# A change to a kernel

A Trainium2 kernel in raw Bass. Each change is traced through the code before it is run; then its result is given, and at the end why.

## The inputs

From the reference program:

~~~python
kernel_name = 'mk_xattn_ffn_d4_seqx_r8_f945d0'
~~~

The reference program's inputs, by name, type and shape:

~~~text
x: float32 [32, 128, 128]
ctx_768: float32 [32, 128, 96]
L0_xattn_Wv: float32 [64, 128]
L0_xattn_bv: float32 [64]
L0_xattn_Wt: float32 [64, 96]
L0_xattn_bt: float32 [64]
L0_ffn_router_w: float32 [8, 128]
L0_ffn_actor_w1: float32 [50, 128]
L0_ffn_actor_b1: float32 [50]
L0_ffn_actor_w2: float32 [6, 50]
L0_ffn_actor_b2: float32 [6]
L0_ffn_gate_w: float32 [8, 336, 128]
L0_ffn_up_w: float32 [8, 336, 128]
L0_ffn_down_w: float32 [8, 128, 336]
L1_xattn_Wq: float32 [128, 128]
L1_xattn_bq: float32 [128]
L1_xattn_Wk: float32 [96, 128]
L1_xattn_bk: float32 [128]
L1_xattn_Wv: float32 [96, 128]
L1_xattn_bv: float32 [128]
L1_ffn_Wr: float32 [128, 8]
L1_ffn_W1: float32 [8, 128, 512]
L1_ffn_W2: float32 [8, 512, 128]
L2_xattn_Wq: float32 [128, 128]
L2_xattn_bq: float32 [128]
L2_xattn_Wk: float32 [96, 128]
L2_xattn_bk: float32 [128]
L2_xattn_Wv: float32 [96, 128]
L2_xattn_bv: float32 [128]
L2_xattn_Wo: float32 [128, 128]
L2_xattn_bo: float32 [128]
L2_ffn_gate_W: float32 [8, 128]
L2_ffn_w1_e: float32 [8, 128, 512]
L2_ffn_w3_e: float32 [8, 128, 512]
L2_ffn_w2_e: float32 [8, 512, 128]
L2_ffn_w1_s: float32 [8, 128, 64]
L2_ffn_w3_s: float32 [8, 128, 64]
L2_ffn_w2_s: float32 [8, 64, 128]
L3_xattn_Wq: float32 [128, 128]
L3_xattn_bq: float32 [128]
L3_xattn_Wk: float32 [128, 96]
L3_xattn_bk: float32 [128]
L3_xattn_Wv: float32 [128, 96]
L3_xattn_bv: float32 [128]
L3_xattn_Wo: float32 [128, 128]
L3_xattn_bo: float32 [128]
L3_ffn_Wr: float32 [128, 8]
L3_ffn_br: float32 [8]
L3_ffn_W1: float32 [8, 128, 256]
L3_ffn_b1: float32 [8, 256]
L3_ffn_W2: float32 [8, 256, 128]
L3_ffn_b2: float32 [8, 128]
~~~

## The kernel

This version passes the check below. Parts that the changes do not touch are left out, as marked.

~~~python
from contextlib import ExitStack
import concourse.bass as bass
from concourse import mybir
ALU = mybir.AluOpType
ACT = mybir.ActivationFunctionType
AX = mybir.AxisListType
F32 = mybir.dt.float32
U32 = mybir.dt.uint32
P = 128
GROUPS = 8
T = 4
N = T * P
C = 96
EXPERTS = 8
LAYERS = 4
HEADS, HD = 16, 8
QUADS = T * 4
HID0 = 64
ACTOR, MAX_K = 50, 6
# ... lines 20 to 35 stand in the diff
ROUNDS = [(1, 0, 4), (1, 4, 4), (2, 0, 4), (2, 4, 4), (3, 0, 2), (3, 2, 2), (3, 4, 2), (3, 6, 1), (3, 7, 1)]
LIST_OF = [0, 1, 2, 0, 1, 2, 1, 0, 2]
MAX_TILES = 40
LIST = STEPS * N
ROWS_D = EXPERTS * LIST + MAX_TILES * P
RING = 8
HIDDEN = {1: 512, 2: 512, 3: 256}
# ... lines 43 to 54 left out
TILES = [tile for segment in SEGMENTS for tile in segment]
# ... lines 56 to 62 left out
SPAN = {1: (-9, 24), 2: (24, 42), 3: (42, 56), 4: (57, 74), 5: (74, 88), 6: (89, 104), 7: (105, 120), 8: (121, 132),
# ... lines 64 to 76 left out
    def __init__(self, sem, per, credit=0, units=LAYERS + 1, reps=GROUPS):
        self.sem, self.credit = sem, credit
        self.per = [per] * units if isinstance(per, int) else list(per) + [0] * (units - len(per))
        self.base = [reps * sum(self.per[:L]) for L in range(units)]
    def at(self, layer, g, k):
        return g * self.per[layer] + (self.base[layer] + self.credit + k)
def build(nc, d, out):
    with ExitStack() as ctx:
        def sb(name, shape):
            return ctx.enter_context(nc.sbuf_tensor(name, shape, F32))
        def bank(name):
            return ctx.enter_context(nc.psum_tensor(name, [P, N], F32))
        def semaphore(name):
            return ctx.enter_context(nc.semaphore(name))
        signals = []
        def signal(name, per, credit=0, **counted):
            s = Signal(semaphore(name), per, credit, **counted)
            signals.append(s)
            return s
        x = sb("x", [P, GROUPS, T, P])
        const = sb("const", [P, 2 * P + 4 + 64 + MAX_K + 8 + 16 + MAX_TILES])
        ident = const[:, 0:P]
        head_mask = const[:, P:P + 4]
        before = const[:, P + 4:P + 68].rearrange("p (e j) -> p e j", j=EXPERTS)
# ... lines 101 to 106 left out
        ones = sb("ones", [P, P])
        half = sb("half", [P, 16])
# ... lines 109 to 115 stand in the diff
        wt0 = sb("wt0", [C + 1, HID0])
# ... lines 117 to 138 left out
        x2T = sb("x2T", [P, 4, N])
# ... lines 140 to 158 left out
        own = front[:, 3 * N:5 * N]
        def gating(name, at, shape):
            wide = shape[1:]
# ... lines 162 to 165 left out
            if len(wide) == 3:
# ... lines 167 to 171 left out
        dl = gating("dl", 544, [P, T, EXPERTS])
        ex = gating("ex", 576, [P, T, EXPERTS])
        rank = gating("rank", 608, [P, T, EXPERTS])
        wsel = gating("wsel", 640, [P, T, EXPERTS])
# ... lines 176 to 182 stand in the diff
        amax = sb("amax", [P, T])
# ... lines 184 to 212 left out
        hid = sb("hid", [P, HRING, N])
# ... lines 214 to 219 stand in the diff
        w_ring += [w[:, RING * P:RING * P + WIDTH[2]] for w in (wg_flat, wu_flat)]
        w_ring += [wd_flat[:, k * WIDTH[2]:(k + 1) * WIDTH[2]] for k in range(2)]
        xsT = sb("xsT", [P, 2, P])
        yg = [ytmp, x2T[:, 0:2, :].rearrange("p s (t d) -> p s t d", t=T), x2T[:, 2:4, :].rearrange("p s (t d) -> p s t d", t=T)]
        hT = hid[:, 0:2, :]
        lists = [nc.dram_tensor(f"list{k}", (ROWS_D, P), F32).ap() for k in range(3)]
        wts = {L: nc.dram_tensor(f"wt{L}", (4 * P + EXPERTS * P, WIDTH[L]), F32).ap() for L in (1, 2, 3)}
        up = [bank(f"up{i}") for i in range(BANKS)]
        Y = bank("Y")
        A, B, D = bank("A"), bank("B"), bank("D")
        Y4 = Y[:, :].rearrange("p (t d) -> p t d", t=T)
        A4 = A[:, :].rearrange("p (t d) -> p t d", t=T)
        B4 = B[:, :].rearrange("p (t d) -> p t d", t=T)
        D4 = D[:, :].rearrange("p (t d) -> p t d", t=T)
        G, U, X = up[0:3]
# ... lines 235 to 244 left out
        YT = Y[:, 0:P]
# ... lines 246 to 252 left out
        rest_loaded = semaphore("rest_loaded")
        consts = semaphore("consts")
        alone = semaphore("alone")
# ... lines 256 to 258 left out
        def two_signals(name, per, credit=0):
            per = [per] * LAYERS if isinstance(per, int) else per
            return [signal(f"{name}0", per[:1], credit), signal(f"{name}1", [0] + per[1:], credit)]
# ... lines 262 to 264 left out
        def norm_signals(name, per=1, credit=0):
# ... lines 266 to 293 left out
        resid = two_signals("resid", 1)
        logits = two_signals("logits", 1)
        lg_done = two_signals("lg_done", 1)
        rank_pool = two_signals("rank_pool", 2)
        compared = two_signals("compared", 1)
        gstep = two_signals("gstep", [12, 5, 5, 5])
        dl_done = two_signals("dl_done", 1)
        ex_done = two_signals("ex_done", 1)
        gates_done = two_signals("gates_done", 1)
        act1_psum = signal("act1_psum", [1, 0, 0, 0])
# ... lines 304 to 306 left out
        act2_psum = signal("act2_psum", [1, 0, 0, 0])
# ... lines 308 to 318 stand in the diff
        pos_done = signal("pos_done", [0, 1, 1, 1])
        scattered = signal("scattered", [0, 16 * 2 * T, 16 * 2 * T, 16 * 2 * T])
        gathered = [signal(f"gathered{s}", [0, 0, 16 * T, 16 * T]) for s in range(2)]
        gathered_last = [[semaphore(f"gathered_last{b}_{s}") for s in range(2)] for b in range(YRING)]
# ... lines 323 to 332 left out
        y_stored = [semaphore(f"y_stored{r}") for r in range(RING)]
# ... lines 334 to 355 stand in the diff
            return [(inside(n - DEPTH), inside(n), inside(n - 1)) for n in range(a, b + DEPTH)]
        def dealt(k, i):
# ... lines 358 to 360 left out
            s0, s1 = SPAN[k]
            return s0 + i * (s1 - s0) // len(turns_of(k))
# ... lines 363 to 409 left out
        def _(sp):
            for s in signals:
                if s.credit:
                    sp.sem_inc(s.sem, s.credit)
# ... lines 414 to 423 left out
            for dst, name in ((ab2[:, :], "ab2"), (bo[:, :, :], "bo"), (br3[:, :], "br3")):
# ... lines 425 to 431 stand in the diff
                if g:
# ... lines 433 to 438 left out
            def clear(k, a, b):
                rows = lists[k].rearrange("(p r a) d -> p r (a d)", p=P, a=T)
                for j in range(a, b):
                    sp.dma_start(rows[:, j * CLEARED:(j + 1) * CLEARED, :],
                                 zeros.unsqueeze(1).to_broadcast([P, CLEARED, N])).then_inc(zeroed[k], 16)
            def trip(g):
# ... lines 445 to 449 left out
                if 1 <= g < GROUPS:
# ... lines 451 to 455 left out
                if g == GROUPS - 1:
                    for k, name in enumerate(PARTS[2]):
# ... lines 458 to 464 stand in the diff
                        transfers(turns)
            def relay(g):
                for L in {1: [1], 3: [2], 5: [3]}.get(g, []):
                    n = HIDDEN[L] // P
                    by_row = wts[L].rearrange("(e p) w -> p e w", p=P)
                    for e0, e1 in ((0, EXPERTS), (EXPERTS, EXPERTS + 3)):
                        some = e1 - e0
                        for k, name in enumerate(PARTS[L]):
                            sp.dma_start(by_row[:, e0:e1, k * HIDDEN[L]:(k + 1) * HIDDEN[L]],
                                         d[name][:, 0:some * n, :].rearrange("p (e c) r -> p e (c r)", c=n))\
                                .then_inc(relaid, 16)
                        if L == 3:
# ... lines 477 to 480 left out
                            sp.dma_start(by_row[:, e0:e1, B2_AT:B2_AT + P],
                                         d["b2_3"].rearrange("(e r) -> e r", r=P)[0:some, :].unsqueeze(0)
                                         .to_broadcast([P, some, P])).then_inc(relaid, 16)
# ... lines 484 to 487 left out
            def tile_row(n):
                _, u, j = TILES[n]
                return sp.value_load(table[0:1, u % 2, 1, j:j + 1], min_val=0, max_val=ROWS_D - P)
            row_of = {}
            def load_tile(n):
                L, u, j = TILES[n]
# ... lines 494 to 500 left out
            def load_weights(n):
                L, u, j = TILES[n]
# ... lines 503 to 556 left out
            sp.wait_ge(out_done, 16 * GROUPS)
        W0_DMAS = 16 * (1 + 15 + 3)
        @block.tensor
        def _(pe):
# ... lines 561 to 564 left out
            def transpose_norm(K, g, w):
                pe.wait_ge(xn_done[K > 0][w].sem, xn_done[K > 0][w].at(K, g, 1))
                rows, to = ((xn2 if w == LN2 else xn) if K else xn0), (A, D, X, X)[K]
                for t in range(T):
                    mm = pe.transpose(to[:, t * P:(t + 1) * P], rows[:, t, :], ident)
# ... lines 570 to 575 stand in the diff
            def queries1(g):
# ... lines 577 to 582 left out
            def values1(g):
                pe.wait_ge(proj_read[1].sem, proj_read[1].at(1, g, 2))
                for t in range(T):
                    mm = pe.matmul(D4[:, t, :], ctxT2[:, 1, t * P:(t + 1) * P], wv[:, 0, :], start=True, stop=True)
                mm.then_inc(proj[1].sem, 1)
            def cosine_products(K, g):
                pe.wait_ge(proj_read[K > 0].sem, proj_read[K > 0].at(K, g, 4))
                pe.sem_inc(alone, 1)
                for j, sq in ((0, vsq), (T, tsq)):
                    for t in range(T):
                        mm = pe.matmul(B[:, j + t:j + t + 1], sq[:, t * P:(t + 1) * P], ones[0:HID0, 0:1],
                                       start=True, stop=True)
                mm.then_inc(cos_psum.sem, 1)
                for t in range(T):
                    mm = pe.matmul(A4[:, t, :], vT[:, t * P:(t + 1) * P], tT[:, t * P:(t + 1) * P],
# ... lines 598 to 603 left out
            def scores1(g):
                pe.wait_ge(proj_read[1].sem, proj_read[1].at(1, g, 3))
                for t in range(T):
                    c = slice(t * P, (t + 1) * P)
                    mm = pe.matmul(D4[:, t, :], qT[:, 1, c], kT[:, c], start=True, stop=True)
                mm.then_inc(score.sem, 1)
            def transpose_probs1(g):
                pe.wait_ge(exp_done.sem, exp_done.at(1, g, 1))
                for t in range(T):
                    mm = pe.transpose(D4[:, t, :], prob[:, 2, t, :], ident)
# ... lines 614 to 631 left out
            def scores(K, g, r):
# ... lines 633 to 636 left out
                S = PAIRS * CHAIN.index((K, g)) + r
# ... lines 638 to 655 left out
            def weigh_values(K, g, t):
# ... lines 657 to 660 left out
                for j in range(4):
                    cols = slice(32 * j, 32 * j + 32)
                    mm = pe.matmul(D[cols, :], va[:, g % 2, t, cols], probT[:, j, :, :].rearrange("p i q -> p (i q)"),
# ... lines 664 to 669 left out
            def project_out(K, g):
                pe.wait_ge(aoT_done.sem, aoT_done.at(K, g, T))
                for t in range(T):
                    mm = pe.matmul(X4[:, t, :], aoT[:, t * P:(t + 1) * P], wo[:, K - 2, :], start=True, stop=True)
                mm.then_inc(wo_done.sem, 1)
            def route(K, g):
# ... lines 676 to 679 left out
                for t in range(T):
                    mm = pe.matmul(to[:, t * EXPERTS:(t + 1) * EXPERTS], rows[:, t * P:(t + 1) * P], wr[:, K, :],
                                   start=True, stop=True)
                mm.then_inc(logits[K > 0].sem, 1)
            def places(K, g):
                pe.wait_ge(mask_done.sem, mask_done.at(K, g, 1))
                pe.sem_inc(alone, 1)
# ... lines 687 to 689 left out
                for t in range(T):
                    mm = pe.matmul(to[:, (t + 1) * EXPERTS:(T + 1) * EXPERTS].rearrange("p (u e) -> p u e", e=EXPERTS),
                                   ones[:, :], mask[:, t, :].unsqueeze(1).to_broadcast([P, T - t, EXPERTS]),
                                   start=False, stop=True, skip_group_check=True)
                mm.then_inc(place_psum.sem, 1)
# ... lines 695 to 697 left out
            def actor_logits(g):
                pe.wait_ge(act_dve.sem, act_dve.at(0, g, 2))
                pe.sem_inc(alone, 1)
                for t in range(T):
# ... lines 702 to 707 stand in the diff
                if s == 4:
                    project0(0, g)
                if s == 6:
                    cosine_products(0, g)
                if s == 8:
                    spread_norms(0, g)
                if s == 14:
                    transpose_norm(0, g, LN2)
                if s == 15:
                    route(0, g)
# ... lines 718 to 723 stand in the diff
                if s == 8:
# ... lines 725 to 737 left out
                if s == 20:
# ... lines 739 to 772 stand in the diff
                r = ROUTED_NO[n]
                if n == 0 or TILES[n - 1][1] != TILES[n][1]:
# ... lines 775 to 781 stand in the diff
                pe.transpose(XT, xs[:, r % RING, :], ident).then_inc(xsT_psum, 1)
            def tile_up(n):
                L, u, j = TILES[n]
                w = weights_of(n)
                if u is None:
# ... lines 787 to 807 left out
                for c in range(HIDDEN[L] // P):
                    mm = pe.matmul(bank_g[:, c * P:(c + 1) * P], w[:, c * P:(c + 1) * P], rows, start=True, stop=True)
                mm.then_inc(tile_g, 1)
                if L == 2:
                    pe.wait_ge(tile_h, n)
                    for c in range(HIDDEN[L] // P):
                        mm = pe.matmul(U[:, c * P:(c + 1) * P], w[:, HIDDEN[L] + c * P:HIDDEN[L] + (c + 1) * P], rows,
                                       start=True, stop=True)
                    mm.then_inc(tile_u, 1)
            def tile_down(n, turned):
                L, u, j = TILES[n]
# ... lines 819 to 918 left out
        def _(act):
# ... lines 920 to 975 left out
            def evacuate_probs(K, g, r, i):
                act.wait_ge(probT_psum.sem, probT_psum.at(K, g, 2 * r + i + 1))
                act.activation(probT[:, (2 * r + i) % 4, :, :], B4[:, :, :], ACT.Copy).then_inc(probT_done.sem, 1)
            def exp_logits(K, g):
                act.wait_ge(dl_done[K > 0].sem, dl_done[K > 0].at(K, g, 1))
                act.activation(ex[K > 0][:, :, :], dl[K > 0][:, :, :], ACT.Exp).then_inc(ex_done[K > 0].sem, 1)
            def layer0(g, s):
                if s == 3:
                    evacuate_norm(0, g, LN1)
                if s == 4:
                    read_rows0(g)
                if s == 5:
                    read_context0(g)
                if s == 14:
                    evacuate_norm(0, g, LN2)
                if s == 15:
                    act.wait_ge(act1_psum.sem, act1_psum.at(0, g, 1))
                    act.activation(ay, A[0:ACTOR, :], ACT.Identity, bias=ab1[:, 0:1]).then_inc(act1.sem, 1)
                if s == 17:
                    exp_logits(0, g)
# ... lines 996 to 1001 stand in the diff
                if s == 8:
# ... lines 1003 to 1009 left out
                if s == 19:
# ... lines 1011 to 1032 stand in the diff
            def tile_hidden(n):
                L = TILES[n][0]
                act.wait_ge(tile_g, n + 1)
                if L == 3:
                    for c in range(HIDDEN[L] // P):
# ... lines 1038 to 1040 left out
                elif L == 2:
                    act.activation(tg[:, n % 2, :], G[:, :], ACT.Tanh, scale=0.5).then_inc(tile_t, 1)
                else:
                    act.activation(hT[:, n % 2, :], up_of(n)[:, :], ACT.Relu).then_inc(tile_h, 1)
            def store_tile(n):
                _, u, j = TILES[n]
# ... lines 1047 to 1059 left out
            def slot(S):
                now, behind, ahead, r = around(S)
                last, _, _, rl = around(S - 1)
# ... lines 1063 to 1090 left out
            run(trip, slot, end, act)
        @block.vector
        def _(dve):
# ... lines 1094 to 1096 left out
            dve.wait_ge(x_loaded, 16)
            dve.wait_ge(consts, 4)
# ... lines 1099 to 1105 stand in the diff
                    dve.wait_ge(resid[K > 0].sem, resid[K > 0].at(K, g, 1))
                dve.wait_ge(mom_done[K > 0][w].sem, mom_done[K > 0][w].at(K, g, 0))
                dve.sem_inc(alone, 1)
# ... lines 1109 to 1112 left out
                dve.sem_inc(alone, 1)
# ... lines 1114 to 1197 left out
            def find_k(K, g):
                dve.wait_ge(act2_psum.sem, act2_psum.at(K, g, 1))
                alp = B[:, 64:64 + T * MAX_K].rearrange("p (t k) -> p t k", t=T)
                wide = [P, T, MAX_K]
# ... lines 1202 to 1217 left out
                dve.wait_ge(gstep[K > 0].sem, gstep[K > 0].at(K, g, 8))
                dve.scalar_tensor_tensor(out=wsel[K > 0][:, :, :], in0=rank[K > 0][:, :, :], scalar=-64.0,
                                         in1=kk[:, :].unsqueeze(2).to_broadcast([P, T, EXPERTS]),
                                         op0=ALU.add, op1=ALU.is_lt).then_inc(gstep[K > 0].sem, 1)
            def gate_finish(K, g):
                wide = [P, T, EXPERTS]
                k = 9 if K == 0 else 2
                dve.wait_ge(gstep[K > 0].sem, gstep[K > 0].at(K, g, k))
                if K == 0:
                    dve.wait_ge(ex_done[K > 0].sem, ex_done[K > 0].at(K, g, 1))
                    dve.tensor_tensor(wsel[K > 0][:, :, :], wsel[K > 0][:, :, :], ex[K > 0][:, :, :], ALU.mult).then_inc(gstep[K > 0].sem, 1)
                else:
                    dve.wait_ge(ex_done[K > 0].sem, ex_done[K > 0].at(K, g, 1))
                    dve.scalar_tensor_tensor(out=wsel[K > 0][:, :, :], in0=rank[K > 0][:, :, :], scalar=2.0, in1=ex[K > 0][:, :, :],
                                             op0=ALU.is_lt, op1=ALU.mult).then_inc(gstep[K > 0].sem, 1)
                dve.wait_ge(gstep[K > 0].sem, gstep[K > 0].at(K, g, k + 1))
                dve.tensor_reduce(gsum[K > 0][:, :], (wsel if K % 2 else ex)[K > 0][:, :, :], AX.X, ALU.add)\
                    .then_inc(gstep[K > 0].sem, 1)
# ... lines 1236 to 1245 stand in the diff
                                  gt[K > 0][:, :, :, :].rearrange("p t e j -> p (t e) j"), AX.X, ALU.add)\
                    .then_inc(gstep[K > 0].sem, 1)
                if K:
                    dve.wait_ge(gstep[K > 0].sem, gstep[K > 0].at(K, g, 2))
                    dve.tensor_scalar(mask[:, :, :], rank[K > 0][:, :, :], 2.0, None, ALU.is_lt).then_inc(mask_done.sem, 1)
            def find_rows(K, g):
                dve.wait_ge(place_psum.sem, place_psum.at(K, g, 1))
                wide, rows = [P, T, EXPERTS], D if K < 2 else X
                dve.tensor_tensor(place[:, :, :], rows[:, 0:T * EXPERTS].rearrange("p (t e) -> p t e", t=T),
                                  next_row[:, :].unsqueeze(1).to_broadcast(wide), ALU.add).then_inc(rstep.sem, 1)
# ... lines 1256 to 1258 left out
                dve.wait_ge(gates_done[K > 0].sem, gates_done[K > 0].at(K, g, 1))
# ... lines 1260 to 1281 left out
            def combine_last(g, s):
# ... lines 1283 to 1285 left out
                for t in range(T):
                    ins = dve.scalar_tensor_tensor(out=x[:, g, t, :], in0=yg[last_buffer(g)][:, s, t, :],
                                                   scalar=routes[:, g, 2 + s, t:t + 1], in1=x[:, g, t, :],
                                                   op0=ALU.mult, op1=ALU.add)
# ... lines 1290 to 1295 stand in the diff
                if s == 6:
                    clamp_norms(g)
                if s == 9:
                    cosines(g)
                if s == 10:
                    add_cosines(g)
                if s == 11:
                    norm_moments(0, g, LN2)
                if s == 13:
                    normalize(0, g, LN2)
                if s == 16:
                    gate_start(0, g)
                if s == 17:
                    rank_sum(0, g)
                    dve.wait_ge(act_pool.sem, act_pool.at(0, g, 1))
                    dve.tensor_scalar(ay2, ay2, GELU_C, 1.0, ALU.mult, ALU.add).then_inc(act_dve.sem, 1)
                if s == 19:
                    dve.wait_ge(act1.sem, act1.at(0, g, 2))
                    dve.scalar_tensor_tensor(out=aa, in0=ath, scalar=1.0, in1=ay, op0=ALU.add, op1=ALU.mult)\
                        .then_inc(act_dve.sem, 1)
                if s == 21:
                    find_k(0, g)
                if s == 22:
                    gate_finish(0, g)
            def layer1(g, s):
# ... lines 1321 to 1337 left out
                if s == 22:
# ... lines 1339 to 1375 stand in the diff
                    dve.wait_ge(tstep.sem, tstep.at(u, 0, k))
                per_list = [P, EXPERTS, 16]
                per_tile = [P, MAX_TILES, EXPERTS]
                if 0 in some:
                    dve.wait_ge(pos_done.sem, pos_done.at(ROUNDS[u][0], last_group(u), 1))
                    dve.tensor_tensor(filled[:, :], next_row[:, :], list_start, ALU.subtract).then_inc(tstep.sem, 1)
                if 1 in some:
                    after(1)
                    dve.tensor_tensor(tcmp, filled[:, :].unsqueeze(2).to_broadcast(per_list),
                                      tile_start.unsqueeze(1).to_broadcast(per_list), ALU.is_gt).then_inc(tstep.sem, 1)
                    after(2)
                    dve.tensor_reduce(ntile[:, :], tcmp, AX.X, ALU.add).then_inc(tstep.sem, 1)
                    dve.tensor_copy(next_row[:, :], list_start)
                if 2 in some:
                    after(3)
                    dve.tensor_tensor(ncmp, ntile[:, :].unsqueeze(1).to_broadcast([P, EXPERTS, EXPERTS]),
                                      before, ALU.mult).then_inc(tstep.sem, 1)
                    after(4)
                    dve.tensor_reduce(tprev[:, :], ncmp, AX.X, ALU.add).then_inc(tstep.sem, 1)
                    after(5)
                    dve.tensor_tensor(tend[:, :], tprev[:, :], ntile[:, :], ALU.add).then_inc(tstep.sem, 1)
                if 3 in some:
                    after(6)
                    dve.tensor_tensor(jcmp, iota_tile.unsqueeze(2).to_broadcast(per_tile),
                                      tend[:, :].unsqueeze(1).to_broadcast(per_tile), ALU.is_ge).then_inc(tstep.sem, 1)
                    after(7)
                    dve.tensor_tensor(jcmp2, jcmp, ntile[:, :].unsqueeze(1).to_broadcast(per_tile),
                                      ALU.mult).then_inc(tstep.sem, 1)
                if 4 in some:
                    after(8)
                    dve.tensor_reduce(tile_e[:, :], jcmp, AX.X, ALU.add)
                    dve.tensor_reduce(tile_o[:, :], jcmp2, AX.X, ALU.add).then_inc(tstep.sem, 1)
                if 5 in some:
                    after(9)
                    dve.tensor_tensor(tile_k[:, :], iota_tile, tile_o[:, :], ALU.subtract).then_inc(tstep.sem, 1)
                    after(10)
                    dve.scalar_tensor_tensor(out=tile_r[:, :], in0=tile_e[:, :], scalar=float(LIST // P),
                                             in1=tile_k[:, :], op0=ALU.mult, op1=ALU.add).then_inc(tstep.sem, 1)
                    after(11)
                    dve.tensor_scalar(table[:, u % 2, 0, :], tile_e[:, :], float(EXPERTS - 1), None, ALU.min)
                    dve.tensor_scalar(table[:, u % 2, 1, :], tile_r[:, :], float(P), None, ALU.mult)\
                        .then_inc(table_done.sem, 1)
# ... lines 1418 to 1501 left out
        def _(pool):
# ... lines 1503 to 1532 left out
            def scatter(K, g, some=range(2 * T)):
                if 0 in some:
                    pool.wait_ge(pos_done.sem, pos_done.at(K, g, 1))
                    if g % STEPS == 0 and (K, g) <= (2, 0):
                        pool.wait_ge(zeroed[2 * (K - 1) + g // STEPS], 16 * 7)
                    u = round_of(K, g)
                    if K == 3 and g == ROUNDS[u][1] and LIST_OF[u] in LIST_OF[4:u]:
                        earlier_round = max(v for v in range(4, u) if LIST_OF[v] == LIST_OF[u])
                        pool.wait_ge(added, 2 * last_group(earlier_round) + 2)
                pool.sem_inc(alone, 1)
                for k in some:
                    s, t = divmod(k, T)
                    pool.indirect_dma_start(
                        out=list_to(K, g)[:, :], in_=xn2[:, t, :], in_offset=None,
                        out_offset=bass.IndirectOffsetOnAxis(ap=pos[:, g, s, t:t + 1], axis=0))\
                        .then_inc(scattered.sem, 16)
# ... lines 1549 to 1573 left out
            def layer0(g, s):
                if s == 0:
                    inverse_deviation(0, g, LN1)
                if s == 6:
                    norms(0, g)
                if s == 11:
                    inverse_deviation(0, g, LN2)
                if s == 16:
                    count_before(0, g)
                    pool.wait_ge(act1.sem, act1.at(0, g, 1))
                    pool.tensor_tensor(ay2, ay, ay, ALU.mult).then_inc(act_pool.sem, 1)
                if s == 17:
                    pool.wait_ge(act_dve.sem, act_dve.at(0, g, 1))
                    pool.tensor_tensor(ay2, ay2, ay, ALU.mult).then_inc(act_pool.sem, 1)
# ... lines 1588 to 1594 left out
            def add_bias(K, g):
                pool.wait_ge(xn_done[K > 0][LN1].sem, xn_done[K > 0][LN1].at(K, g, 1))
                pool.sem_inc(alone, 1)
# ... lines 1598 to 1631 stand in the diff
                if coming and not first_of_round(*coming) and r in (3, 4):
# ... lines 1633 to 1654 left out
def kernel(**inputs):
# ... lines 1656 to 1659 left out
    ident = np.eye(P, dtype=np.float32)
    head_mask = (np.arange(P)[:, None] // HD % 4 == np.arange(4)[None, :]).astype(np.float32)
    before = np.broadcast_to(np.tril(np.ones((EXPERTS, EXPERTS), np.float32), -1).reshape(1, 64), (P, 64))
    iota1 = np.broadcast_to(np.arange(1, MAX_K + 1, dtype=np.float32)[None, :], (P, MAX_K))
# ... lines 1664 to 1670 stand in the diff
        return w.reshape(-1, P, P).transpose(1, 0, 2)
    host = {
        "const": np.concatenate([ident, head_mask, before, iota1, np.triu(ident * 0 + 1, 1), list_start,
                                 tile_start, iota_tile], axis=1),
        "x": a["x"].reshape(GROUPS, T, P, P),
        "ctxT": a["ctx_768"].reshape(GROUPS, N, C).transpose(0, 2, 1),
        "wv0": a["L0_xattn_Wv"].T, "wt0": a["L0_xattn_Wt"].T,
        "bt0": a["L0_xattn_bt"].reshape(1, HID0), "bv0": a["L0_xattn_bv"].reshape(HID0, 1),
        "aw1": a["L0_ffn_actor_w1"].T, "ab1": a["L0_ffn_actor_b1"].reshape(ACTOR, 1),
# ... lines 1680 to 1682 left out
        "bq": np.stack([a[f"L{K}_xattn_bq"] for K in (1, 2, 3)], axis=1),
# ... lines 1684 to 1686 left out
        "bk": np.stack([a[f"L{K}_xattn_bk"] for K in (1, 2, 3)])[None],
# ... lines 1688 to 1696 stand in the diff
        "wd2": np.concatenate([rows(a["L2_ffn_w2_e"]), rows(a["L2_ffn_w2_s"])], axis=1),
        "wg3": columns(a["L3_ffn_W1"]), "wd3": rows(a["L3_ffn_W2"]),
        "b1_3": a["L3_ffn_b1"].reshape(-1), "b2_3": a["L3_ffn_b2"].reshape(-1),
# ... lines 1700 to 1709 left out
~~~

## The check

Each version is built for the chip and then run in the instruction-level simulator with its race detector on. The run must end, and the outputs must be finite and agree with the reference within bounds. A version can fail by a data race, a semaphore race, a deadlock, NaN or inf, wrong values, a read of memory that it has not written, or a refusal by the build. The simulator fills memory that was never written with NaN and refuses most reads of bytes that still belong to an earlier tile. The race detector takes semaphore waits and drains, with what follows from them, as order. Queue order serves between TensorE's matmuls and transposes, except in the row-tile case below; on another engine it does not order a compute instruction's write after an earlier compute instruction's read, whatever the distance. It also counts as data races, when nothing orders them, two engines on one PSUM bank and 32-partition quadrant, reads included; two matmuls from different row tiles of one tiling mode into one bank and quadrant; and two Pool instructions in which different Q7 cores both read or both write the same 16 partitions, the cores being counted from each operand's start partition. A wait on an engine's compute instruction covers its earlier compute instructions. Most reads of SBUF or PSUM bytes last written under another tensor's name are refused, padding included.

## Change 1, to the kernel above

~~~diff
--- before.py
+++ after.py
@@ -20,16 +20,19 @@
 LN_EPS, COS_EPS = 1e-5, 1e-8
 NORM2_MIN = 1e-37
 GELU_A, GELU_C = 0.7978845608028654, 0.044715
-ROWS = [112, 128, 128, 128]
-PER_UNIT = [3, 4, 4, 2]
-UNITS = [8, 8, 9, 8]
+ROWS = [128, 128, 128, 128]
+PER_UNIT = [21, 4, 4, 2]
+UNITS = [1, 8, 9, 8]
+SHARE = P // EXPERTS
 GATED = [True, False, True, False]
 CHUNKS = [a * b for a, b in zip(PER_UNIT, UNITS)]
 LAG = 2
 HRING = 4
 BANKS = 4
 TRIP = CHUNKS[0]
+LEAD = 4
 OVER = 4
+ENDING = 28
 GATE_SCALE = [0.5, 1.0, 0.25, 1.0]
 SHARED_GATE = 0.5 * 0.5 / 8
 STEPS = GROUPS // 2
@@ -109,7 +112,7 @@
         eps = sb("eps", [P, T])
         wg = sb("wg0", [P, CHUNKS[0], ROWS[0]])
         wu = sb("wu0", [P, CHUNKS[0], ROWS[0]])
-        wd = sb("wd0", [P, CHUNKS[0], P])
+        wd = sb("wd0", [P, 24, P])
         w_tile = sb("w_tile", [P, WFRONT, WIDTH[2]])
         w_shared = sb("w_shared", [P, WIDTH[2]])
         wv0 = sb("wv0", [P, HID0])
@@ -176,7 +179,6 @@
         nlmax = gating("nlmax", 672, [P, T])
         gsum = gating("gsum", 676, [P, T])
         grec = gating("grec", 680, [P, T])
-        gates = sb("gates", [P, 2, T, EXPERTS])
         gstat = sb("gstat", [P, T, EXPERTS])
         al = sb("al", [P, T, MAX_K])
         aeq = sb("aeq", [P, T, MAX_K])
@@ -214,6 +216,8 @@
         tg = sb("tg", [P, 2, N])
         uc = sb("uc", [P, 2, N])
         ytmp = sb("ytmp", [P, 2, T, P])
+        gateT = [ytmp[:, k, :, :].rearrange("p t d -> p (t d)") for k in range(2)]
+        gates = x2T[:, 2, :]
         wg_flat, wu_flat, wd_flat = (w[:, :, :].rearrange("p c r -> p (c r)") for w in (wg, wu, wd))
         xs, ys = (w[:, 0:RING * P].rearrange("p (r d) -> p r d", r=RING) for w in (wg_flat, wu_flat))
         w_ring = [w_tile[:, k, :] for k in range(WFRONT)]
@@ -308,11 +312,12 @@
         g_ready = signal("g_ready", [CHUNKS[0]])
         u_ready = signal("u_ready", [CHUNKS[0]])
         t_ready = signal("t_ready", [CHUNKS[0]])
-        up_read = [signal(f"up_read{b}", [CHUNKS[0] // 2], 1) for b in range(BANKS)]
+        up_read = [signal(f"up_read{b}", 0, 1) for b in range(BANKS)]
         hid_ready = signal("hid_ready", [CHUNKS[0]], 2)
-        y_ready = signal("y_ready", [EXPERTS])
-        y_read = signal("y_read", [EXPERTS], 1)
-        x_added = signal("x_added", [EXPERTS], 1)
+        gates_psum = signal("gates_psum", [1])
+        gateT_done = signal("gateT_done", [1])
+        y_ready = signal("y_ready", [1])
+        x_added = signal("x_added", [1], 1)
         mask_done = signal("mask_done", [0, 1, 1, 1])
         place_psum = signal("place_psum", [0, 1, 1, 1])
         rstep = signal("rstep", [0, 4, 4, 4])
@@ -334,22 +339,23 @@
         wt_loaded = [semaphore(f"wt_loaded{r}") for r in range(WRING)]
         tstep = signal("tstep", 11, units=len(ROUNDS), reps=1)
         table_done = signal("table_done", 1, units=len(ROUNDS), reps=1)
-        def up_bank(L, i, which=0):
-            return 2 * (i % 2) + which, i // 2
+        def up_bank(g, i, which=0):
+            n = TRIP * g + i
+            return 2 * (n % 2) + which, n // 2
         def in_trip(trip):
             turns = turns_of(0) if trip == GROUPS else []
-            for s in range(TRIP + (OVER if trip == GROUPS else 0)):
+            for s in range(-LEAD if trip < 0 else 0, ENDING if trip == GROUPS else TRIP):
                 chunk = TRIP * trip + s if 0 <= trip < GROUPS else None
-                group0 = trip + 1 if trip + 1 < GROUPS else None
+                layer0 = [(trip + 1, s + LEAD), (trip + 2, s + LEAD - TRIP)]
+                layer0 = [(g, s0) for g, s0 in layer0 if g < GROUPS and s0 >= 0]
                 group1, s1 = (trip - 1, s) if s >= OVER else (trip - 2, s + TRIP)
                 now = [turn for i, turn in enumerate(turns) if dealt(0, i) == s]
-                yield s, chunk, group0, group1 if 0 <= group1 < GROUPS else None, s1, now
+                yield s, chunk, layer0, group1 if 0 <= group1 < GROUPS else None, s1, now
         def due(trip, s):
             n = TRIP * trip + s - LAG
             last = TRIP * GROUPS
             down = n if 0 <= n < last else None
-            e = n // PER_UNIT[0] - 1
-            return down, e if n % PER_UNIT[0] == 0 and 0 <= e < last // PER_UNIT[0] and n <= last else None
+            return down, n // TRIP - 1 if n % TRIP == 0 and TRIP <= n <= last else None
         def turns_of(k):
             a, b = FIRST[k], FIRST[k + 1]
             inside = lambda n: n if a <= n < b else None
@@ -425,7 +431,7 @@
                 sp.dma_start(dst, d[name].partition_broadcast(P)).then_inc(w_loaded, 16)
             sp.dma_start(wg[:, :, :], d["wg0"]).then_inc(rest_loaded, 16)
             sp.dma_start(wu[:, :, :], d["wu0"]).then_inc(rest_loaded, 16)
-            sp.dma_start(wd[0:ROWS[0], :, :], d["wd0"]).then_inc(rest_loaded, 16)
+            sp.dma_start(wd[:, 0:CHUNKS[0], :], d["wd0"]).then_inc(rest_loaded, 16)
             sp.dma_start(x[:, 1:GROUPS, :, :], d["x"][1:GROUPS].rearrange("g t p d -> p g t d")).then_inc(rest_loaded, 16)
             sp.wait_ge(consts, 4)
             def load_context(g):
@@ -458,7 +464,7 @@
                         sp.dma_start(w_shared[:, k * HIDDEN[2]:(k + 1) * HIDDEN[2]].rearrange("p (c r) -> p c r", r=P),
                                      d[name][:, CHUNKS[2] - 4:CHUNKS[2], :]).then_inc(shared_loaded, 16)
                 if g == GROUPS:
-                    sp.wait_ge(y_ready.sem, y_ready.at(0, GROUPS - 1, EXPERTS))
+                    sp.wait_ge(y_ready.sem, y_ready.at(0, GROUPS - 1, 1))
                     for done in zeroed:
                         sp.wait_ge(done, 16 * 7)
                     for *_, turns in in_trip(g):
@@ -570,6 +576,8 @@
                 mm.then_inc(xnT_psum[K > 0][w].sem, 1)
             def project0(K, g):
                 pe.wait_ge(xnT_done[0][LN1].sem, xnT_done[0][LN1].at(0, g, 1))
+                if g:
+                    pe.wait_ge(gateT_done.sem, gateT_done.at(0, g - 1, 1))
                 pe.matmul(B[0:HID0, :], wv0[:, :], xnT0, start=True, stop=True).then_inc(proj[0].sem, 1)
                 pe.wait_ge(ctx_loaded, 16 * (g + 1))
                 pe.matmul(A[0:HID0, :], wt0[:, :], ctxT2[:, 0, :], start=True, stop=True).then_inc(proj[0].sem, 1)
@@ -702,6 +710,11 @@
                     mm = pe.matmul(B[:, 64 + t * MAX_K:64 + (t + 1) * MAX_K], aa[:, t * P:(t + 1) * P],
                                    aw2[:, :], start=True, stop=True)
                 mm.then_inc(act2_psum.sem, 1)
+            def turn_gates(g):
+                pe.wait_ge(gates_done[0].sem, gates_done[0].at(0, g, 1))
+                for t in range(T):
+                    mm = pe.transpose(B4[:, t, :], gates[:, t * P:(t + 1) * P], ident)
+                mm.then_inc(gates_psum.sem, 1)
             def layer0(g, s):
                 if s == 3:
                     transpose_norm(0, g, LN1)
@@ -718,6 +731,8 @@
                     actor_hidden(g)
                 if s == 20:
                     actor_logits(g)
+                if s == 24:
+                    turn_gates(g)
             def layer1(g, s):
                 if s == 7:
                     transpose_norm(1, g, LN1)
@@ -739,34 +754,35 @@
                     route(1, g)
                 if s == 23:
                     places(1, g)
-            def up_product(g, i):
+            def up_product(n):
+                g, i = divmod(n, TRIP)
                 if i == 0:
                     pe.wait_ge(x2T_done.sem, x2T_done.at(0, g, 1))
                 for which, w, ready in ((0, wg, g_ready), (1, wu, u_ready)):
-                    b, turn = up_bank(0, i, which)
-                    pe.wait_ge(up_read[b].sem, up_read[b].at(0, g, turn))
-                    pe.matmul(up[b][0:ROWS[0], :], w[:, i, :], x2T[:, g % 2, :], start=True, stop=True)\
+                    b, turn = up_bank(g, i, which)
+                    pe.wait_ge(up_read[b].sem, up_read[b].at(0, 0, turn))
+                    pe.matmul(up[b][:, :], w[:, i, :], x2T[:, g % 2, :], start=True, stop=True)\
                         .then_inc(ready.sem, 1)
-            def down_product(g, i):
-                rows, e, c = ROWS[0], i // PER_UNIT[0], i % PER_UNIT[0]
+            def down_product(n):
+                g, i = divmod(n, TRIP)
                 pe.wait_ge(hid_ready.sem, hid_ready.at(0, g, i + 1))
-                if c == 0:
-                    pe.wait_ge(y_read.sem, y_read.at(0, g, e))
-                for t in range(T):
-                    mm = pe.matmul(Y4[:, t, :], hid[0:rows, i % HRING, t * P:(t + 1) * P], wd[0:rows, i, :],
-                                   start=(c == 0 and t == 0), stop=(c == PER_UNIT[0] - 1), skip_group_check=True)
-                if c == PER_UNIT[0] - 1:
+                if i == 0:
+                    pe.wait_ge(x_added.sem, x_added.at(0, g, 0))
+                for t in range(T):
+                    mm = pe.matmul(Y4[:, t, :], hid[:, n % HRING, t * P:(t + 1) * P], wd[:, i, :],
+                                   start=(i == 0 and t == 0), stop=(i == TRIP - 1), skip_group_check=True)
+                if i == TRIP - 1:
                     mm.then_inc(y_ready.sem, 1)
             def trip(g):
-                for s, chunk, group0, group1, s1, turns in in_trip(g):
+                for s, chunk, groups0, group1, s1, turns in in_trip(g):
                     if chunk is not None:
-                        up_product(g, s)
+                        up_product(chunk)
                     down, _ = due(g, s)
                     if down is not None:
-                        down_product(*divmod(down, TRIP))
+                        down_product(down)
                     tile_turns(turns)
-                    if group0 is not None:
-                        layer0(group0, s)
+                    for group0, s0 in groups0:
+                        layer0(group0, s0)
                     if group1 is not None:
                         layer1(group1, s1)
             def transpose_rows(n):
@@ -775,7 +791,7 @@
                     if n:
                         pe.wait_ge(tile_y_read, n)
                     else:
-                        pe.wait_ge(y_read.sem, y_read.at(0, GROUPS - 1, EXPERTS))
+                        pe.wait_ge(x_added.sem, x_added.at(0, GROUPS - 1, 1))
                 else:
                     pe.wait_ge(xsT_done, r)
                 pe.wait_ge(xs_loaded[r % RING], 16 * (r // RING + 1))
@@ -996,6 +1012,9 @@
                 if s == 18:
                     act.wait_ge(act_pool.sem, act_pool.at(0, g, 2))
                     act.activation(ath, ay2, ACT.Tanh, scale=GELU_A).then_inc(act1.sem, 1)
+                if s == 24:
+                    act.wait_ge(gates_psum.sem, gates_psum.at(0, g, 1))
+                    act.activation(gateT[g % 2], B[:, :], ACT.Copy).then_inc(gateT_done.sem, 1)
             def layer1(g, s):
                 if s == 7:
                     evacuate_norm(1, g, LN1)
@@ -1011,22 +1030,18 @@
                     evacuate_norm(1, g, LN2)
                 if s == 22:
                     exp_logits(1, g)
-            def hidden(g, i):
-                rows = ROWS[0]
-                b, turn = up_bank(0, i)
+            def hidden(n):
+                g, i = divmod(n, TRIP)
+                b, turn = up_bank(g, i)
                 act.wait_ge(g_ready.sem, g_ready.at(0, g, i + 1))
                 act.wait_ge(hid_ready.sem, hid_ready.at(0, g, i - 1))
-                act.activation(tg[0:rows, i % 2, :], up[b][0:rows, :], ACT.Tanh, scale=0.5)\
-                    .then_inc(t_ready.sem, 1)
-                b, turn = up_bank(0, i, 1)
-                act.wait_ge(u_ready.sem, u_ready.at(0, g, i + 1))
-                act.activation(uc[0:rows, i % 2, :], up[b][0:rows, :], ACT.Copy).then_inc(up_read[b].sem, 1)
+                act.activation(tg[:, n % 2, :], up[b][:, :], ACT.Tanh, scale=0.5).then_inc(t_ready.sem, 1)
             def trip(g):
-                for s, chunk, group0, group1, s1, turns in in_trip(g):
+                for s, chunk, groups0, group1, s1, turns in in_trip(g):
                     if chunk is not None:
-                        hidden(g, s)
-                    if group0 is not None:
-                        layer0(group0, s)
+                        hidden(chunk)
+                    for group0, s0 in groups0:
+                        layer0(group0, s0)
                     if group1 is not None:
                         layer1(group1, s1)
                     tile_turns(turns)
@@ -1099,7 +1114,7 @@
             dve.tensor_copy(next_row[:, :], list_start)
             def norm_moments(K, g, w):
                 if w == LN1 and K == 1:
-                    dve.wait_ge(x_added.sem, x_added.at(0, g, EXPERTS))
+                    dve.wait_ge(x_added.sem, x_added.at(0, g, 1))
                 if w == LN1 and K > 1:
                     dve.wait_ge(combined.sem, combined.at(K, g, 1))
                 if w == LN2:
@@ -1236,10 +1251,16 @@
                 dve.wait_ge(gstep[K > 0].sem, gstep[K > 0].at(K, g, k + 2))
                 dve.reciprocal(grec[K > 0][:, :], gsum[K > 0][:, :]).then_inc(gstep[K > 0].sem, 1)
                 dve.wait_ge(gstep[K > 0].sem, gstep[K > 0].at(K, g, k + 3))
-                dve.scalar_tensor_tensor(out=gstat[:, :, :] if K else gates[:, g % 2, :, :],
-                                         in0=wsel[K > 0][:, :, :], scalar=GATE_SCALE[K],
-                                         in1=grec[K > 0][:, :].unsqueeze(2).to_broadcast(wide),
-                                         op0=ALU.mult, op1=ALU.mult).then_inc(gates_done[K > 0].sem, 1)
+                if K:
+                    dve.scalar_tensor_tensor(out=gstat[:, :, :], in0=wsel[1][:, :, :], scalar=GATE_SCALE[K],
+                                             in1=grec[1][:, :].unsqueeze(2).to_broadcast(wide),
+                                             op0=ALU.mult, op1=ALU.mult).then_inc(gates_done[1].sem, 1)
+                else:
+                    wide = [P, T, EXPERTS, SHARE]
+                    dve.scalar_tensor_tensor(out=gates.rearrange("p (t e k) -> p t e k", t=T, k=SHARE),
+                                             in0=wsel[0].unsqueeze(3).to_broadcast(wide), scalar=GATE_SCALE[0],
+                                             in1=grec[0].unsqueeze(2).unsqueeze(3).to_broadcast(wide),
+                                             op0=ALU.mult, op1=ALU.mult).then_inc(gates_done[0].sem, 1)
             def rank_sum(K, g):
                 dve.wait_ge(rank_pool[K > 0].sem, rank_pool[K > 0].at(K, g, 2))
                 dve.tensor_reduce(rank[K > 0][:, :, :].rearrange("p t e -> p (t e)"),
@@ -1290,6 +1311,8 @@
                 ins.then_inc(added, 1)
             def layer0(g, s):
                 if s == 0:
+                    if g == 1:
+                        dve.wait_ge(rest_loaded, 4 * 16)
                     norm_moments(0, g, LN1)
                 if s == 2:
                     normalize(0, g, LN1)
@@ -1339,37 +1362,38 @@
                     rank_sum(1, g)
                 if s == 23:
                     gate_finish(1, g)
-                if s == TRIP:
+                if s == 24:
                     find_rows(1, g)
-            def hidden(g, i):
-                rows, (b, turn) = ROWS[0], up_bank(0, i)
+            def hidden(n):
+                g, i = divmod(n, TRIP)
+                if i == 0:
+                    dve.wait_ge(gateT_done.sem, gateT_done.at(0, g, 1))
+                b, turn = up_bank(g, i, 1)
+                dve.wait_ge(u_ready.sem, u_ready.at(0, g, i + 1))
+                dve.wait_ge(hid_ready.sem, hid_ready.at(0, g, i - 1))
+                dve.tensor_tensor(uc[:, n % 2, :], up[b][:, :], gateT[g % 2], ALU.mult).then_inc(up_read[b].sem, 1)
+                b, turn = up_bank(g, i)
                 dve.wait_ge(t_ready.sem, t_ready.at(0, g, i + 1))
-                dve.scalar_tensor_tensor(out=tg[0:rows, i % 2, :], in0=tg[0:rows, i % 2, :], scalar=1.0,
-                                         in1=up[b][0:rows, :], op0=ALU.add, op1=ALU.mult)\
-                    .then_inc(up_read[b].sem, 1)
-            def weigh_expert(g, e):
-                if e == 0:
-                    dve.wait_ge(gates_done[0].sem, gates_done[0].at(0, g, 1))
-                dve.wait_ge(y_ready.sem, y_ready.at(0, g, e + 1))
-                dve.wait_ge(x_added.sem, x_added.at(0, g, max(e - 1, 0)))
-                dve.tensor_tensor(ytmp[:, e % 2, :, :], Y4[:, :, :],
-                                  gates[:, g % 2, :, e].unsqueeze(2).to_broadcast([P, T, P]), ALU.mult)\
-                    .then_inc(y_read.sem, 1)
+                dve.scalar_tensor_tensor(out=tg[:, n % 2, :], in0=tg[:, n % 2, :], scalar=1.0, in1=up[b][:, :],
+                                         op0=ALU.add, op1=ALU.mult).then_inc(up_read[b].sem, 1)
+            def add_experts(g):
+                dve.wait_ge(y_ready.sem, y_ready.at(0, g, 1))
+                dve.tensor_tensor(x[:, g, :, :], x[:, g, :, :], Y4[:, :, :], ALU.add).then_inc(x_added.sem, 1)
             def trip(g):
-                for s, chunk, group0, group1, s1, turns in in_trip(g):
-                    _, expert = due(g, s)
-                    if expert is not None:
-                        weigh_expert(*divmod(expert, EXPERTS))
+                for s, chunk, groups0, group1, s1, turns in in_trip(g):
+                    _, complete = due(g, s)
+                    if complete is not None:
+                        add_experts(complete)
                     if chunk is not None:
-                        hidden(g, s)
+                        hidden(chunk)
                     tile_turns(turns)
-                    if group0 is not None:
-                        layer0(group0, s)
+                    for group0, s0 in groups0:
+                        layer0(group0, s0)
                     if group1 is not None:
                         layer1(group1, s1)
-                    if g == STEPS + 1 and s in (1, 3, 5, 7, 8, 10):
-                        make_table(0, [(1, 3, 5, 7, 8, 10).index(s)])
-                    if g == GROUPS and s == TRIP + OVER - 2:
+                    if g == STEPS + 1 and s in (4, 6, 8, 9, 11, 13):
+                        make_table(0, [(4, 6, 8, 9, 11, 13).index(s)])
+                    if g == GROUPS and s == ENDING - 2:
                         make_table(1)
             def make_table(u, some=range(6)):
                 def after(k):
@@ -1598,34 +1622,25 @@
                 pool.tensor_tensor(x[:, g, :, :], x[:, g, :, :],
                                    bo[:, K - 2, :].unsqueeze(1).to_broadcast([P, T, P]), ALU.add)\
                     .then_inc(bo_done.sem, 1)
-            def hidden(g, i):
-                rows = ROWS[0]
+            def hidden(n):
+                g, i = divmod(n, TRIP)
                 for which in (0, 1):
-                    b, turn = up_bank(0, i, which)
-                    pool.wait_ge(up_read[b].sem, up_read[b].at(0, g, turn + 1))
-                pool.tensor_tensor(hid[0:rows, i % HRING, :], tg[0:rows, i % 2, :], uc[0:rows, i % 2, :],
-                                   ALU.mult).then_inc(hid_ready.sem, 1)
-            def add_expert(g, e):
-                pool.wait_ge(y_read.sem, y_read.at(0, g, e + 1))
-                pool.wait_ge(x_added.sem, x_added.at(0, g, e))
-                pool.sem_inc(alone, 1)
-                pool.tensor_tensor(x[:, g, :, :], x[:, g, :, :], ytmp[:, e % 2, :, :], ALU.add)\
-                    .then_inc(x_added.sem, 1)
+                    b, turn = up_bank(g, i, which)
+                    pool.wait_ge(up_read[b].sem, up_read[b].at(0, 0, turn + 1))
+                pool.tensor_tensor(hid[:, n % HRING, :], tg[:, n % 2, :], uc[:, n % 2, :], ALU.mult)\
+                    .then_inc(hid_ready.sem, 1)
             def trip(g):
-                for s, chunk, group0, group1, s1, _ in in_trip(g):
-                    _, expert = due(g, s)
-                    if expert is not None:
-                        add_expert(*divmod(expert, EXPERTS))
+                for s, chunk, groups0, group1, s1, _ in in_trip(g):
                     if chunk is not None:
-                        hidden(g, s)
-                    if group0 is not None:
-                        layer0(group0, s)
+                        hidden(chunk)
+                    for group0, s0 in groups0:
+                        layer0(group0, s0)
                     if group1 is not None:
                         layer1(group1, s1)
-                    if 0 <= g - 2 and 1 <= s <= 2 * T:
-                        scatter(1, g - 2, [s - 1])
-                    if g == GROUPS and s > TRIP:
-                        scatter(1, GROUPS - 1, [[0, 1, 2], [3, 4, 5], [6, 7]][s - TRIP - 1])
+                    if 0 <= g - 2 and OVER <= s < OVER + 2 * T:
+                        scatter(1, g - 2, [s - OVER])
+                    if g == GROUPS and s > 24:
+                        scatter(1, GROUPS - 1, [[0, 1, 2], [3, 4, 5], [6, 7]][s - 25])
             def slot(S):
                 now, behind, ahead, r = around(S)
                 coming, before_coming = around(S + PAIRS)[2], around(S)[2]
@@ -1664,7 +1679,7 @@
     spread = lambda row: np.broadcast_to(row.astype(np.float32)[None, :], (P, len(row)))
     list_start, tile_start = spread(np.arange(EXPERTS) * LIST), spread(np.arange(LIST // P) * P)
     iota_tile = spread(np.arange(MAX_TILES))
-    e, r0 = EXPERTS, ROWS[0]
+    e = EXPERTS
     def columns(w):
         return w.transpose(1, 0, 2).reshape(P, -1, P)
     def rows(w):
@@ -1688,9 +1703,9 @@
         "bv": np.stack([a[f"L{K}_xattn_bv"] for K in (1, 2, 3)])[None],
         "wo": np.stack([a["L2_xattn_Wo"], a["L3_xattn_Wo"].T], axis=1),
         "bo": np.stack([a["L2_xattn_bo"], a["L3_xattn_bo"]]),
-        "wg0": a["L0_ffn_gate_w"].reshape(-1, r0, P).transpose(2, 0, 1),
-        "wu0": a["L0_ffn_up_w"].reshape(-1, r0, P).transpose(2, 0, 1),
-        "wd0": a["L0_ffn_down_w"].reshape(e, P, PER_UNIT[0], r0).transpose(3, 0, 2, 1).reshape(r0, -1, P),
+        "wg0": a["L0_ffn_gate_w"].reshape(e, -1, SHARE, P).transpose(3, 1, 0, 2).reshape(P, -1, P),
+        "wu0": a["L0_ffn_up_w"].reshape(e, -1, SHARE, P).transpose(3, 1, 0, 2).reshape(P, -1, P),
+        "wd0": a["L0_ffn_down_w"].reshape(e, P, -1, SHARE).transpose(0, 3, 2, 1).reshape(P, -1, P),
         "wg1": columns(a["L1_ffn_W1"]), "wd1": rows(a["L1_ffn_W2"]),
         "wg2": np.concatenate([columns(a["L2_ffn_w1_e"]), columns(a["L2_ffn_w1_s"])], axis=1),
         "wu2": np.concatenate([columns(a["L2_ffn_w3_e"]), columns(a["L2_ffn_w3_s"])], axis=1),
~~~

### Trace

1. Hunks in order.
   - Constants: `ROWS[0]` 112→128, `PER_UNIT[0]`/`UNITS[0]` become 21 and 1, `SHARE` = 16, `TRIP` 24→21, `LEAD` = 4, `ENDING` = 28.
   - SBUF: `wd` keeps 24 chunks, the old `gates` goes, `gateT` views `ytmp`, `gates` views `x2T[:, 2, :]`.
   - Signals: `up_read` with per 0, new `gates_psum` and `gateT_done`, `y_read` gone, `y_ready`/`x_added` once per group.
   - Schedule: `up_bank`, `in_trip`, `due`.
   - SP: the `wd` load and the last `y_ready` wait.
   - PE: `project0` wait, `turn_gates` into B, up and down products by n.
   - ACT: copy of B to `gateT`, `uc` copy removed.
   - DVE: rest wait, wide gates, `uc` product, `add_experts`, table steps.
   - Pool: `hidden`, `add_expert` removed, scatter steps.
   - Host: weight layouts.

2. Arithmetic. The old hidden width per expert is 3·112 = 336 = 21·16. `reshape(e, -1, SHARE, P).transpose(3, 1, 0, 2)` gives [P, 21, e, 16], so row e·16+k of each chunk belongs to expert e. `wd0` becomes [e, 16, 21, P], then [128, 21, 128], the same rows. `gates` is laid out (t e k); transposing 128 columns per t puts e·16+k on partitions and tokens on columns, which is the multiplier `uc` needs. Scale 0.5 with `tg + 1` times g keeps the SiLU form. Summing 21 chunks sums over the experts. The values agree.

3. Space. `wg` is 21·128 = 2688 words, as 24·112 was. `wd` is unchanged, and the removal of `gates` shrinks the total. The load fills chunks 0..20 and `down_product` reads i ≤ 20, so nothing unwritten is read.

4. Layer 0 schedule. Trip -1 runs s = -4..20: group 0 gets s0 = 0..24, and group 1 gets s0 = 0..3 at s = 17..20. Trip 0 gives group 1 s0 = 4..24 and group 2 s0 = 0..3. Trip 6 ends group 7 at 24. No stage is lost or repeated.

5. Does group 1 read x before it arrives? Its stage 0 is now in trip -1. `dve.wait_ge(rest_loaded, 4 * 16)` matches the four DMAs wg, wu, wd and x; stages 2 and 3 follow from DVE's result. Closed.

6. Up banks. n = 0 uses banks 0 and 1, turn 0; n = 1 uses banks 2 and 3; n = 21 (group 1, i = 0) uses banks 2 and 3, turn 10; n = 167 uses them at turn 83. PE waits `at(0, 0, turn)` = 1 + turn, meaning credit plus turn reads; each bank gets one DVE increment per use. Pool waits turn + 2, so both `tg` and `uc` are complete. A parity of i instead of n would break at 21, but bank, `tg`, `uc` and `hid` slots all use n.

7. Buffer reuse in the chunk loop. `hid_ready.at(0, g, i - 1)` = 21g + i + 1, credit 2 included, so chunks through n-2 are finished: `tg` and `uc` slot n%2 are free for ACT and DVE. For `hid`, Pool's write n follows DVE's read, which follows `u_ready` of n; PE issued down n-3 before it, covering n-4. ACT reads the first bank for Tanh and DVE reads it only after `t_ready`, so they do not collide. `uc` has one PSUM input and one SBUF input, and DVE may do that; the Trainium skill's PSUM page permits at most one PSUM tensor input.

8. Y. The first down product of g waits `x_added.at(0, g, 0)` = g + 1, the credit plus g adds. `start` only at i = 0, t = 0 clears the bank's bits; the PSUM page of the Trainium skill says the other columns then overwrite, then add. `due` gives n = 21 at trip 1, s = 2, and n = 168 at trip 8, s = 2. `add_experts` waits `y_ready` g + 1. Layer 1's first norm waits g + 2. The x write by DVE follows earlier x readers through the chain to `y_ready`. Tile work waits value 9, after eight adds.

9. Can B be overwritten while in use? `turn_gates(g)` waits `gates_done`, issued by DVE after `find_k` and the cosine reads of B; ACT's older reads are behind `ex_done`. The ACT copy waits `gates_psum`. The next B writer, `project0(g + 1)`, waits `gateT_done.at(0, g, 1)`. Printed layer 1 code uses D. Clean.

10. `gates` has one slot. DVE writes g+1 in trip g, s = 18, but at s = 0 DVE waited `gateT_done` of g, which follows the PE transposes. `gateT[g % 2]` for g+2 is written in trip g+1, s = 20; ACT's `hid_ready` waits there cover all `uc` products of g. Both keep their parent tensor's name. Whether layer 1 writes `x2T[:, 2, :]` stands in left-out lines.

11. Overlap of g's s0 21..24 with g+1's 0..3. DVE emits `gate_finish(g)` at s = 18 and `normalize(g + 1)` at s = 19; PE's transpose into A waits `xn_done`, so A's older readers are finished. Whether the first gating set in `front` shares columns with `xn0` is not printed.

12. Deadlock? At s = 20 PE needs `gates_done` (DVE s = 18); ACT then needs `gates_psum`, followed by `xnT_psum` of g+1, in PE's own order. PE at trip g, s = 0 needs `xnT_done` from ACT's s = 20 and `gateT_done` before it. DVE at s = 0 needs `gateT_done`, then `u_ready`, which PE issues before layer 0. No cycle.

13. Layer 1 end. s1 runs 4..24; `find_rows` falls at s = 3 of trip g+2 and the scatter at s = 4..11. In trip 8, `find_rows(1, 7)` is at s = 24, scatters at 25..27 index 0..2, `make_table(1)` at 26. Group 3's places come at trip 5, s = 3, and `make_table(0)` starts at s = 4. Consistent. `dealt` for k = 0 is left out; the range of s still ends at 27.

14. Wide gate operands are [P, T, E, 16], three free dims, as `gt` already has, with zero steps only on inputs. `wsel[0].unsqueeze` needs an access pattern; `gating`'s return is left out.

15. Forecast. No printed line yields a fault. The riskiest new access is the single `gates` slot with its round trip through bank B, closed by `gateT_done` waits on PE and DVE. The remaining doubt lies in unseen aliasing of `x2T` and `front`. A pass is expected.

Verdict before the run: it passes the check (chance of passing: 76 in 100).

### Result

The version was refused by the build.

~~~text
AssertionError: scalar_tensor_tensor: in1 lowers to [[7680, 128], [1, 4], [0, 8], [0, 16]], which has 3 free dimensions of more than one element; the compiler back end takes at most two besides the partition dimension (contiguous dimensions merge: slice or rearrange the operand so that they do, or issue one scalar_tensor_tensor per outer index) (the compiler back end: "ScalarTensorTensor instruction requires 2D or 3D inputs")
  line 406, in run: trip(-1)
  line 1391, in trip: layer0(group0, s0)
  line 1342, in layer0: gate_finish(0, g)
  line 1260, in gate_finish: dve.scalar_tensor_tensor(out=gates.rearrange("p (t e k) -> p t e k", t=T, k=SHARE),
~~~

## Trying a fix

The build refuses in1 of the wide gate product in `gate_finish(0, g)`, first reached from `trip(-1)`. After the partition pair [7680, 128], the broadcast of `grec[0]` keeps [1, 4], [0, 8] and [0, 16]: tokens step by one, while experts and `SHARE` repeat. These are three free dimensions, and `scalar_tensor_tensor` takes two. The change set this off with `wide = [P, T, EXPERTS, SHARE]` and the second `unsqueeze(3)` on `grec[0]`. Step 14 accepted three on the precedent of `gt`, whose printed use is a reduction. A repair that still writes the same 512 columns by `scalar_tensor_tensor` must do so with at most two free dimensions per operand. One product per t does so for every operand, whatever the strides, and keeps the operand shapes equal; no other printed `scalar_tensor_tensor` of the change has three.

~~~diff
--- before.py
+++ after.py
@@ -1257,9 +1257,12 @@
                                              op0=ALU.mult, op1=ALU.mult).then_inc(gates_done[1].sem, 1)
                 else:
-                    wide = [P, T, EXPERTS, SHARE]
-                    dve.scalar_tensor_tensor(out=gates.rearrange("p (t e k) -> p t e k", t=T, k=SHARE),
-                                             in0=wsel[0].unsqueeze(3).to_broadcast(wide), scalar=GATE_SCALE[0],
-                                             in1=grec[0].unsqueeze(2).unsqueeze(3).to_broadcast(wide),
-                                             op0=ALU.mult, op1=ALU.mult).then_inc(gates_done[0].sem, 1)
+                    wide = [P, EXPERTS, SHARE]
+                    for t in range(T):
+                        ins = dve.scalar_tensor_tensor(
+                            out=gates[:, t * P:(t + 1) * P].rearrange("p (e k) -> p e k", k=SHARE),
+                            in0=wsel[0][:, t, :].unsqueeze(2).to_broadcast(wide), scalar=GATE_SCALE[0],
+                            in1=grec[0][:, t:t + 1].unsqueeze(2).to_broadcast(wide),
+                            op0=ALU.mult, op1=ALU.mult)
+                    ins.then_inc(gates_done[0].sem, 1)
             def rank_sum(K, g):
                 dve.wait_ge(rank_pool[K > 0].sem, rank_pool[K > 0].at(K, g, 2))
~~~

Each product now has only experts and `SHARE` as free dimensions, and the four fill disjoint 128-column pieces in the same order. Only the last increments `gates_done[0]`, so its count stays one per group and a wait on it covers the earlier three. The patch adds no memory. What remains is whatever the refusal hid: likely an overlap of `gates`, `ytmp` or `front` with a left-out user in the new schedule. A pass is more likely than not. Chance of passing: 66 in 100.

The patched version passed the check.

The run confirms that the patched version builds and passes the check; it was not run on a chip. The patch cures the fault for the check: four products replace one and write the same 512 columns, with no wait added. It gives up the single wide instruction and keeps the rest of the change. The message names only `in1`; the run did not test whether the other two operands needed the split.

## Why change 1 failed

The rule comes from the message: besides the partition dimension, `scalar_tensor_tensor` takes at most two free dimensions of more than one element, counted after contiguous ones merge. The builder keeps two neighbouring step-0 dimensions apart. Before the change the product had shape [P, T, EXPERTS], and `grec` was broadcast over experts alone, so its two free dimensions stayed within the limit.

On a chip. The build refuses this version, so no program exists and nothing reaches a chip.

The trace in hindsight. Step 14 went wrong. It wrote: "Wide gate operands are [P, T, E, 16], three free dims, as `gt` already has, with zero steps only on inputs." The count of three is right for `grec[0]`, but it was accepted by analogy. The printed use of `gt` is a `tensor_reduce` whose input is rearranged `"p t e j -> p (t e) j"`, so it was no precedent for a `scalar_tensor_tensor` with three. The other printed `scalar_tensor_tensor` calls on the gates have at most two, such as those with shape [P, T, EXPERTS]. Comparing step and count pairs with those calls would have singled this operand out before the run, although the limit itself was not printed until the message. The forecast in step 15 fell with step 14: "No printed line yields a fault" is false, because the refused `in1` is a printed line of the change.

To carry over. When a change reshapes a `scalar_tensor_tensor` operand, for example with chained `unsqueeze` and `to_broadcast`, write out each operand's step and count pairs, merge the contiguous ones and count the free dimensions of more than one element that are left; more than two besides the partition dimension is refused by the build.
